# A change to a kernel

A Trainium2 kernel in raw Bass. Each change is traced through the code before it is run; then its result is given, and at the end why.

## The inputs

From the reference program:

~~~python
kernel_name = 'mk_gnn_resnorm_d4_gnn_r32_1004f0'
~~~

The reference program's inputs, by name, type and shape:

~~~text
x: float32 [10000, 512]
src: int32 [5000]
dst: int32 [5000]
edge_weight: float32 [5000]
L0_gnn_W_self: float32 [512, 512]
L0_gnn_b_self: float32 [512]
L0_gnn_W_neigh: float32 [512, 512]
L0_gnn_b_neigh: float32 [512]
L0_gnn_ln_gamma: float32 [512]
L0_gnn_ln_beta: float32 [512]
L1_gnn_self_w: float32 [512, 512]
L1_gnn_self_b: float32 [512]
L1_gnn_neigh_w: float32 [512, 512]
L1_gnn_neigh_b: float32 [512]
L2_gnn_weight: float32 [512, 512]
L3_gnn_W: float32 [512, 1536]
~~~

## The kernel

This version passes the check below. Parts that the changes do not touch are left out, as marked.

~~~python
from contextlib import ExitStack
import concourse.bass as bass
from concourse import mybir
F32 = mybir.dt.float32
F32R = mybir.dt.float32r
BF16 = mybir.dt.bfloat16
I32 = mybir.dt.int32
ALU = mybir.AluOpType
ACT = mybir.ActivationFunctionType
AX_X = mybir.AxisListType.X
P = 128
UNROLL = 4
class Tile:
    def __init__(self, loop, offset):
        self.loop, self.offset = loop, offset
        self.slot = offset % UNROLL
        self.half = offset % 2
    def times(self, size, add=0):
        if isinstance(self.loop, int):
            return self.offset * size + add
        return self.loop * (UNROLL * size) + (self.offset * size + add)
    def turn(self, size):
        whole = (self.offset // UNROLL + 1) * size
        return whole if isinstance(self.loop, int) else self.loop * size + whole
    def has(self, back):
        return not isinstance(self.loop, int) or self.offset >= back
class Count:
    def __init__(self, sem, per=1):
        self.sem, self.per, self.base = sem, per, 0
    def upto(self, tile, back=0):
        return tile.times(self.per, self.base + self.per * (1 - back))
    def all(self, n):
        return self.base + self.per * n
    def close(self, n):
        self.base += self.per * n
# ... lines 36 to 38 left out
    def sem(self, tile):
        return self.sems[tile.slot]
# ... lines 41 to 46 left out
def in_steps(eng, n, stages):
    deepest = max(lag for lag, _ in stages)
    first = -(-(deepest + UNROLL) // UNROLL)
    last = n // UNROLL
    def straight(steps):
        for s in steps:
            for lag, stage in stages:
                if 0 <= s - lag < n:
                    stage(Tile(0, s - lag))
    if last - first < 2:
        straight(range(n + deepest))
        return
    straight(range(first * UNROLL))
    with eng.Fori(first, last) as i:
        for j in range(UNROLL):
            for lag, stage in stages:
                stage(Tile(i, j - lag))
    straight(range(last * UNROLL, n + deepest))
def build(nc, x, src, dst, edge_weight, w_self0, b_self0, w_neigh0, b_neigh0, gamma, beta,
# ... lines 66 to 73 left out
    ET = -(-E // P)
    EP = ET * P
    ER = E // ET
    HEADS = 8
    FH = D // HEADS
    PAD_NODE = NT * P - 1
    NOWHERE = 4 * EP
# ... lines 81 to 83 left out
    assert ER * ET == E and ER <= P and PAD_NODE >= N and D == DC * P and NT <= P and NT * P < 32768
    assert PAIRS == ET - 1 and 0 < PAIR_REST <= P
# ... lines 86 to 91 left out
    with ctx:
        def sb(name, shape, dt, where=ctx):
            return where.enter_context(nc.sbuf_tensor(name, shape, dt))
        def pb(name, shape, dt, where):
            return where.enter_context(nc.psum_tensor(name, shape, dt))
        def sem(name):
            return ctx.enter_context(nc.semaphore(name))
# ... lines 99 to 120 left out
        class WeightSplit:
            def __init__(self, where, jobs, landed=None):
                self.jobs = jobs
                self.chunks_before = DC * weights_split[0]
                self.landed = landed or weight_landed
                self.landed_value = 16 * len(jobs) if landed else 16 * (weights_loaded[0] + len(jobs))
                weights_loaded[0] += 0 if landed else len(jobs)
                self.stage = sb(f"w_stage_{weights_split[0]}", [P, len(jobs), DC, D], F32, where)
                weights_split[0] += len(jobs)
            def load(self, sp):
                for k, (w, _) in enumerate(self.jobs):
                    sp.dma_start(self.stage[:, k], w.rearrange("(c p) n -> p c n", p=P)).then_inc(self.landed, 16)
            def high_chunk(self, act, n):
                k, c = divmod(n, DC)
                act.wait_ge(self.landed, self.landed_value)
                nc.scalar.activation(w_hi[self.jobs[k][1]][:, c], self.stage[:, k, c], ACT.Copy)\
                    .then_inc(weight_hi_done, 1)
            def low_chunk(self, dve, n):
                k, c = divmod(n, DC)
                slot = self.jobs[k][1]
# ... lines 141 to 143 left out
            def high(self, act):
                for n in range(DC * len(self.jobs)):
                    self.high_chunk(act, n)
            def low(self, dve):
                for n in range(DC * len(self.jobs)):
                    self.low_chunk(dve, n)
            def early(self, chunk, eng):
                def stage(t):
                    if isinstance(t.loop, int) and t.offset < DC * len(self.jobs):
                        chunk(eng, t.offset)
                return stage
        with ExitStack() as ph:
# ... lines 156 to 168 left out
            ident_b = sb("ident_b", [P, P], BF16, ph)
            earlier = sb("earlier", [P, P], F32, ph)
            below = sb("below", [P, P], F32, ph)
# ... lines 172 to 178 stand in the diff
            base = sb("base", [P, P], F32, ph)
            empty = sb("empty", [P, P], F32, ph)
            last_pos = sb("last_pos", [P, P], F32, ph)
            table = sb("table", [P, 2, 2 * P], F32, ph)
# ... lines 183 to 189 left out
            back = sb("back", [ET, P + 2, 4], F32, ph)
            same_t = sb("same_t", [ET, P], BF16, ph)
            src_t = sb("src_t", [ET, P], F32, ph)
# ... lines 193 to 199 stand in the diff
            HOT_TILES = 10
            assert ET % HOT_TILES == 0
            edges_in = sem("edges_in")
            src_all_in = sem("src_all_in")
            src_all_done = sem("src_all_done")
            edge_clear = sem("edge_clear")
            iotas = sem("iotas")
# ... lines 207 to 214 stand in the diff
            offsets_mm = sem("offsets_mm")
            nodes_mm = sem("nodes_mm")
            table_done = Count(sem("table_done"))
# ... lines 218 to 233 left out
            def _(sp):
# ... lines 235 to 239 left out
                first_weights.load(sp)
# ... lines 241 to 246 left out
                for t in range(0, ET, 8):
                    sp.dma_start(back[t:t + 8], bass.AP(records.tensor, 4 * P * t, [[4 * P, 8], [1, 4 * (P + 2)]])
# ... lines 249 to 253 left out
                sp.dma_start(sorted_src_row[:, 0:1], guard[:, 0:1]).then_inc(rows_out, 16)
                sp.wait_ge(rows_out, 48)
                sp.dma_start(same_run[:], same_run_row[0, :].partition_broadcast(P)).then_inc(rows_in, 16)
            @block.gpsimd
# ... lines 258 to 263 stand in the diff
                    pool.wait_ge(rank_summed.sem, rank_summed.upto(t))
                    pool.wait_ge(rec_copied.sem, rec_copied.upto(t))
                    pool.sem_inc(pool_steps, 1)
                    nc.gpsimd.indirect_dma_start(
                        records, bass.IndirectOffsetOnAxis(ap=cur_rank[:, t.slot:t.slot + 1], axis=0),
                        cur_rec[:, t.slot, :], None).then_inc(scattered.sem(t), 16)
# ... lines 270 to 275 stand in the diff
                    if t.has(2):
                        act.wait_ge(looked.sem, looked.upto(t, 2))
                    nc.scalar.activation(hot_hi_t[:, t.half, :], p_hot[t.half][:], ACT.Copy).then_inc(hot_copied.sem, 1)
                def copy_rec(t):
# ... lines 280 to 282 left out
                    nc.scalar.activation(cur_rec[:, t.slot, :].unsqueeze(1), rec[:, bass.ds(t.times(1), 1), :],
                                         ACT.Copy).then_inc(rec_copied.sem, 1)
                in_steps(act, ET, [(0, copy_hot), (3, copy_rec)])
            @block.vector
            def _(dve):
                links = [0]
                def link(ins):
                    links[0] += 1
                    ins.then_inc(chain, 1)
                    dve.wait_ge(chain, links[0])
# ... lines 293 to 295 left out
                nc.vector.memset(guard[:], -1.0).then_inc(edge_clear, 1)
                nc.vector.memset(src_all[:, E:EP], float(PAD_NODE))
                nc.vector.memset(ones_row[:], 1.0)
# ... lines 299 to 305 stand in the diff
                nc.vector.tensor_scalar(ident[:], iota[:], iota_part[:, 0:1], None, ALU.is_equal)
                nc.vector.tensor_scalar(ident_b[:], iota[:], iota_part[:, 0:1], None, ALU.is_equal).then_inc(consts, 1)
                nc.vector.tensor_scalar(earlier[:], iota[:], iota_part[:, 0:1], None, ALU.is_lt)
# ... lines 309 to 314 left out
                link(nc.vector.tensor_scalar(lo_i[:], edge_ints[:, 0, :], P - 1, None, ALU.bitwise_and))
                nc.vector.tensor_copy(hi_of[:], hi_i[:])
                link(nc.vector.tensor_copy(lo_of[:], lo_i[:]))
                for t in range(0, ET, HOT_TILES):
                    for hot, part in ((hot_lo, lo_of), (hot_hi, hi_of)):
                        last = nc.vector.tensor_tensor(
                            hot[:, t * P:(t + HOT_TILES) * P].rearrange("p (t j) -> p t j", j=P),
# ... lines 322 to 336 stand in the diff
                dve.wait_ge(offsets_mm, 1)
                nc.vector.tensor_scalar(row_offset[:], p_misc[:, 0:1], 1.0, None, ALU.add)
                nc.vector.tensor_scalar(row_offset1[:], p_misc[:, 0:1], -1.0, None, ALU.add)
                link(nc.vector.tensor_scalar(empty[:], total, 0.0, float(NOWHERE), ALU.is_equal, ALU.mult))
                nc.vector.scalar_tensor_tensor(last_pos[:], prefix[:], row_offset1[:, 0:1], empty[:], ALU.add, ALU.add)\
                    .then_inc(last_pos_done, 1)
                nc.vector.tensor_copy(table[:, 0, P:2 * P], total)
                nc.vector.tensor_copy(table[:, 1, P:2 * P], total)
                link(nc.vector.scalar_tensor_tensor(base[:], prefix[:], row_offset[:, 0:1], total, ALU.add, ALU.subtract))
# ... lines 346 to 352 stand in the diff
                    same = src_all[:].rearrange("p (q t) -> p q t", t=ET)[:, :, column]
                    if t.has(1):
                        dve.wait_ge(ranked.sem, ranked.upto(t, 1))
                    nc.vector.scalar_tensor_tensor(junk[:, 0, :], same.rearrange("p q o -> p (q o)"), rec[:, column, 0],
                                                   earlier[:], ALU.is_equal, ALU.mult, accum_out=rank_b[:, column])
                    at = bass.ds(t.times(P), P)
                    dve.wait_ge(looked.sem, looked.upto(t))
                    nc.vector.scalar_tensor_tensor(junk[:, 1, :], p_look[t.half][:, 0:P], 1.0, hot_lo[:, at],
                                                   ALU.mult, ALU.mult, accum_out=rank_a[:, column])
                    nc.vector.scalar_tensor_tensor(junk[:, 2, :], p_look[t.half][:, P:2 * P], 1.0, hot_lo[:, at],
                                                   ALU.mult, ALU.mult, accum_out=rec[:, column, 3])\
                        .then_inc(ranked.sem, 1)
                def sum_rank(t):
                    column = bass.ds(t.times(1), 1)
# ... lines 367 to 369 left out
                    nc.vector.tensor_tensor(cur_rank[:, t.slot:t.slot + 1], rank_a[:, column], rank_b[:, column], ALU.add)\
                        .then_inc(rank_summed.sem, 1)
                dve.wait_ge(src_all_done, 1)
                in_steps(dve, ET, [(0, make_table), (3, sum_rank), (2, rank)])
# ... lines 374 to 380 left out
                for f in range(3):
                    last = nc.vector.tensor_copy(col_t[:, f, :], back[:, 1:P + 1, f + 1])
                link(nc.vector.tensor_tensor(same_next[:], back[:, 2:P + 2, 0], back[:, 1:P + 1, 0], ALU.is_equal))
                last = nc.vector.scalar_tensor_tensor(last_t[:], same_next[:], float(NOWHERE), back[:, 1:P + 1, 0],
                                                      ALU.mult, ALU.add)
                last.then_inc(rows_ready, 1)
# ... lines 387 to 390 left out
                nc.vector.tensor_copy(dst_idx[:], p_misc[:, 256 + ET:256 + 2 * ET])
                nc.vector.tensor_copy(weight_at[:], p_misc[:, 256 + 2 * ET:256 + 3 * ET])
                link(nc.vector.tensor_scalar(invdeg_at[:], p_misc[:, 256 + 3 * ET:256 + 4 * ET], 1.0, None, ALU.max))
# ... lines 394 to 409 stand in the diff
                    .then_inc(offsets_mm, 1)
                def turn(t):
                    pe.wait_ge(consts, 2)
                    if t.has(2):
                        pe.wait_ge(hot_copied.sem, hot_copied.upto(t, 2))
                    nc.tensor.transpose(p_hot[t.half][:], hot_hi[:, bass.ds(t.times(P), P)], ident_b[:])\
                        .then_inc(hot_turned.sem, 1)
                def look(t):
# ... lines 418 to 421 left out
                    nc.tensor.matmul(p_look[t.half][:], hot_hi_t[:, t.half, :], table[:, t.half, :],
                                     start=True, stop=True).then_inc(looked.sem, 1)
                in_steps(pe, ET, [(0, turn), (1, look)])
# ... lines 425 to 427 left out
                for f, rows in enumerate((src_t[:], col_t[:, 0, :], col_t[:, 1, :], col_t[:, 2, :], last_t[:])):
                    last = nc.tensor.transpose(p_misc[:, 256 + f * ET:256 + (f + 1) * ET], rows, ident[0:ET, 0:ET])
                last.then_inc(cols_mm, 1)
# ... lines 431 to 481 left out
        SUM, NEG_MEAN, SQUARES, STD, RSTD, SHIFT = 0, 1, 2, 3, 6, 9
        STATS = 12
        def norm_steps(norm, y, y_ready, stats, junk, target, target_free, width=1):
            def column(t, k, w=1):
                return stats[:, t.slot, k:k + w]
            def mean(eng, t):
                eng.wait_ge(y_ready.sem, y_ready.upto(t))
                eng.tensor_tensor(column(t, NEG_MEAN), column(t, SUM), mean_factor[:], ALU.mult)\
# ... lines 490 to 494 left out
            def std(act, t):
                act.wait_ge(norm.squares.sem, norm.squares.upto(t))
                for k, (factor, _) in enumerate(NESTED_VARIANCE[:width]):
                    last = nc.scalar.activation(column(t, STD + k), column(t, SQUARES), ACT.Sqrt,
                                                bias=var_term[:, k:k + 1], scale=factor / D)
                last.then_inc(norm.std.sem, 1)
# ... lines 501 to 503 left out
            def shift(eng, t):
                eng.wait_ge(norm.rstd.sem, norm.rstd.upto(t))
                if width == 1:
                    shifted = eng.tensor_tensor(column(t, SHIFT), column(t, RSTD), column(t, NEG_MEAN), ALU.mult)
                else:
                    shifted = eng.tensor_scalar(column(t, SHIFT, width), column(t, RSTD, width), column(t, NEG_MEAN),
                                                None, ALU.mult)
# ... lines 511 to 518 left out
        def pick_index(eng, t, picked, cur, indices):
            eng.tensor_copy(cur[:, t.slot:t.slot + 1], indices[:, bass.ds(t.times(1), 1)])\
# ... lines 521 to 524 left out
        def gather_rows(to, x_dram, cur, t, landed):
            nc.gpsimd.indirect_dma_start(to[:, t.slot, :], None, x_dram,
                                         bass.IndirectOffsetOnAxis(ap=cur[:, t.slot:t.slot + 1], axis=0))\
                .then_inc(landed.sem(t), 16)
        def scatter_steps(norm, cur, done, y_dram):
# ... lines 530 to 533 left out
            def scatter(t):
                nc.gpsimd.wait_ge(norm.applied.sem, norm.applied.upto(t))
                index_ready(nc.gpsimd, t, last_picked)
                nc.gpsimd.indirect_dma_start(
                    y_dram, bass.IndirectOffsetOnAxis(ap=cur[:, t.slot:t.slot + 1], axis=0),
                    done[:, t.slot, :], None, bounds_check=N - 1, oob_is_err=False).then_inc(rows_scattered.sem(t), 16)
            return pick_last, scatter
        def split_product(bank, hi, lo, slot, w_cols=slice(None)):
            for c in range(DC):
                for a, w in ((hi, w_hi), (hi, w_lo), (lo, w_hi)):
                    last = nc.tensor.matmul(bank, a[:, c, :], w[slot][:, c, w_cols],
# ... lines 545 to 551 stand in the diff
            hi = sb(f"edge_hi{layer}", [P, UNROLL, DC, P], F32R, ph)
            lo = sb(f"edge_lo{layer}", [P, UNROLL, DC, P], F32R, ph)
            rows = sb(f"rows{layer}", [P, UNROLL, D], F32, ph)
            bias_in = sb(f"bias_in_e{layer}", [P, 2, D], F32, ph)
            bias = sb(f"bias_e{layer}", [P, D], F32, ph)
            turned_bank = [pb(f"pt_e{layer}{k}", [P, DC, P], F32, ph) for k in range(2)]
            sums = sb(f"sums{layer}", [P, UNROLL, DC, P], F32, ph)
            product_bank = [pb(f"pp_e{layer}{k}", [P, D], F32, ph) for k in range(2)]
            if to_nodes:
                own = sb(f"own{layer}", [P, UNROLL, D], F32, ph)
                cur_own = sb(f"cur_own{layer}", [P, UNROLL], I32, ph)
                cur_last = sb(f"cur_last{layer}", [P, UNROLL], I32, ph)
                y = sb(f"y{layer}", [P, UNROLL, D], F32, ph)
                junk = sb(f"junk_e{layer}", [P, 2, D], F32, ph)
                stats = sb(f"stats{layer}", [P, UNROLL, STATS], F32, ph)
# ... lines 567 to 570 left out
                pick_last, scatter = scatter_steps(norm_outer, cur_last, rows, y_dram)
            weights = WeightSplit(ph, jobs)
            late_weights = WeightSplit(ph, late_jobs, sem("late_weight_landed")) if late_jobs else None
# ... lines 574 to 582 stand in the diff
                    sp.dma_start(neigh_rows[EP:EP + 1, :], fill).then_inc(fill_stored.sem, 16)
                def store(t):
# ... lines 585 to 592 stand in the diff
            def gpsimd(pool):
                def pick_neighbour(t):
                    if t.has(UNROLL):
                        pool.wait_ge(turned.sem, turned.upto(t, UNROLL))
                    pick_index(pool, t, index_picked, cur, dst_idx)
                def gather(t):
                    index_ready(pool, t, index_picked)
                    gather_rows(e, x_dram, cur, t, gathered)
                def gather_own(t):
# ... lines 602 to 604 left out
                    gather_rows(own, x_dram, cur_own, t, gathered2)
                if to_nodes:
                    in_steps(pool, ET, [(0, pick_neighbour), (4, gather_own), (0, gather), (10, scatter)])
                else:
                    in_steps(pool, ET, [(0, pick_neighbour), (0, gather)])
            def scalar(act):
                def weigh(t):
                    act.wait_ge(gathered.sem(t), gathered.landed(t))
                    nc.scalar.activation(e[:, t.slot, :], e[:, t.slot, :], ACT.Copy,
                                         scale=weight_at[:, bass.ds(t.times(1), 1)]).then_inc(scaled.sem, 1)
                def high(t):
                    act.wait_ge(summed.sem, summed.upto(t))
# ... lines 617 to 623 stand in the diff
                    stages += [(6, norm("squares", act)), (6, norm("std", act)), (8, norm("apply", act))]
                in_steps(act, ET, stages)
                if late_jobs:
                    act.wait_ge(product_done.sem, product_done.all(ET))
                    late_weights.high(act)
            def vector(dve):
                if biases:
                    dve.wait_ge(consts_in.sem, consts_in.all(len(biases)))
                    nc.vector.tensor_tensor(bias[:], bias_in[:, 0, :], bias_in[:, 1, :], ALU.add)\
                        .then_inc(consts_made.sem, 1)
                if layer == 0:
                    dve.wait_ge(rows_in, 16)
                def run_sums(t):
# ... lines 637 to 642 left out
                    for c in range(DC):
                        start = sums[:, (t.slot - 1) % UNROLL, c, P - 1:P] if t.has(1) else 0.0
                        last = nc.vector.tensor_tensor_scan(
                            sums[:, t.slot, c, :], same_run[:, bass.ds(t.times(P), P)],
                            turned_bank[t.half][:, c, :], start, ALU.mult, ALU.add)
                    last.then_inc(summed.sem, 1)
# ... lines 649 to 654 left out
                def rows_out(t):
# ... lines 656 to 658 left out
                    if not t.has(1):
                        dve.wait_ge(consts_made.sem, consts_made.all(1))
                    factor = invdeg_at[:, bass.ds(t.times(1), 1)] if by_degree else 1.0
                    nc.vector.scalar_tensor_tensor(rows[:, t.slot, :], product_bank[t.half][:], factor, bias[:],
                                                   ALU.mult, ALU.add).then_inc(rows_done.sem, 1)
                def residual(t):
# ... lines 665 to 668 left out
                    nc.vector.scalar_tensor_tensor(
                        y[:, t.slot, :], product_bank[t.half][:], 1.0, own[:, t.slot, :], ALU.mult, ALU.add,
                        accum_out=stats[:, t.slot, SUM:SUM + 1]).then_inc(y_done.sem, 1)
                def pick_own(t):
                    if t.has(UNROLL):
                        dve.wait_ge(gathered2.sem(t), gathered2.landed(t, 1))
                    pick_index(dve, t, own_picked, cur_own, src_idx)
# ... lines 676 to 685 stand in the diff
                def turn(t):
                    if by_weight:
                        pe.wait_ge(scaled.sem, scaled.upto(t))
# ... lines 689 to 692 left out
                    for c in range(DC):
                        last = nc.tensor.transpose(turned_bank[t.half][:, c, :], e[:, t.slot, c * P:(c + 1) * P],
                                                   ident[:])
                    last.then_inc(turned.sem, 1)
                def product(t):
                    pe.wait_ge(low_done.sem, low_done.upto(t))
                    if t.has(2):
                        reader = y_done if to_nodes else rows_done
# ... lines 701 to 703 left out
                in_steps(pe, ET, [(0, turn), (3, product)])
            def close():
                for count in (index_picked, turned, summed, high_done, low_done, product_done):
                    count.close(ET)
                for ring in (gathered, rows_scattered if to_nodes else rows_stored):
# ... lines 709 to 711 left out
                if biases:
                    consts_in.close(len(biases))
                    consts_made.close(1)
                    fill_stored.close(1)
                if to_nodes:
# ... lines 717 to 723 left out
        def node_programs(ph, layer, x_dram, y_drams, slot, jobs):
            inner = layer == 0
            nested = not inner
            xs = sb(f"x{layer}", [P, UNROLL, D], F32, ph)
            g = sb(f"g{layer}", [P, UNROLL, D], F32, ph)
            cur = sb(f"cur_n{layer}", [P, UNROLL], I32, ph)
            hi = sb(f"x_hi{layer}", [P, 2, DC, P], F32R, ph)
            lo = sb(f"x_lo{layer}", [P, 2, DC, P], F32R, ph)
            y = sb(f"y{layer}", [P, UNROLL, D], F32, ph)
            done = [sb(f"done{layer}{k}", [P, UNROLL, D], F32, ph) for k in range(len(y_drams))]
            junk = sb(f"junk_n{layer}", [P, 2, D], F32, ph)
            stats = sb(f"stats{layer}", [P, UNROLL, STATS], F32, ph)
            gamma_beta = sb(f"gamma_beta{layer}", [P, 2, D], F32, ph)
            turned_bank = [pb(f"pt_n{layer}{k}", [P, DC, P], F32, ph) for k in range(2)]
            product_bank = [pb(f"pp_n{layer}{k}", [P, D], F32, ph) for k in range(2)]
# ... lines 739 to 743 left out
            weights = WeightSplit(ph, jobs)
# ... lines 745 to 755 left out
            def load(sp, t):
                if t.has(UNROLL):
                    sp.wait_ge(y_done.sem, y_done.upto(t, UNROLL))
                    if inner:
                        sp.wait_ge(x_plus_beta.sem, x_plus_beta.upto(t, UNROLL))
                n = NREST if isinstance(t.loop, int) and t.offset == NT - 1 else P
                sp.dma_start(xs[0:n, t.slot, :], x_dram[bass.ds(t.times(P), n), :])\
                    .then_inc(x_landed.sem(t), 16)
            def load_first(sp):
                for k, b in enumerate(rows_in):
                    sp.dma_start(gamma_beta[:, k, :], b.partition_broadcast(P)).then_inc(node_consts_in.sem, 16)
                for n in range(UNROLL):
                    load(sp, Tile(0, n))
            def sync(sp):
                def load_next(t):
                    if t.has(UNROLL):
                        load(sp, t)
                def store(t):
                    n = NREST if isinstance(t.loop, int) and t.offset == NT - 1 else P
                    for k, y_dram in enumerate(y_drams):
                        applied = (norm_outer.applied, applied_twice)[k]
                        sp.wait_ge(applied.sem, applied.upto(t))
                        sp.dma_start(y_dram[bass.ds(t.times(P), n), :], done[k][0:n, t.slot, :])\
                            .then_inc(stores[k].sem(t), 16)
                def load_weights(t):
                    if isinstance(t.loop, int) and t.offset == 0:
                        weights.load(sp)
                in_steps(sp, NT, [(0, load_next), (3, load_weights), (11 if inner else 7, store)])
                for ring in stores:
                    for s, v in ring.used(NT):
                        sp.wait_ge(s, v)
            def gpsimd(pool):
                for s, v in rows_stored.used(ET):
                    pool.wait_ge(s, v)
                pool.wait_ge(fill_stored.sem, fill_stored.all(1))
# ... lines 791 to 796 left out
                def add_beta(t):
# ... lines 798 to 800 left out
                    nc.gpsimd.tensor_tensor(xb[:, t.slot, :], xs[:, t.slot, :], gamma_beta[:, 1, :], ALU.add)\
                        .then_inc(x_plus_beta.sem, 1)
                def apply_twice(t):
# ... lines 804 to 807 left out
                    nc.gpsimd.tensor_scalar(done[1][:, t.slot, :], y[:, t.slot, :],
                                            stats[:, t.slot, RSTD + 1:RSTD + 2], stats[:, t.slot, SHIFT + 1:SHIFT + 2],
                                            ALU.mult, ALU.add).then_inc(applied_twice.sem, 1)
# ... lines 811 to 815 left out
            def scalar(act):
                def high(t):
# ... lines 818 to 822 left out
                if inner:
                    stages = [(9, norm2("apply", act)), (0, high), (4, norm1("squares", act)),
                              (7, norm2("squares", act)), (4, norm1("std", act)), (7, norm2("std", act))]
                else:
                    stages = [(5, norm1("apply", act)), (0, high), (3, norm1("squares", act)),
                              (3, norm1("std", act))]
                def split_weights(t):
                    if isinstance(t.loop, int) and t.offset == 0:
                        act.wait_ge(product_done.sem, product_done.all(ET))
                    weights.early(weights.high_chunk, act)(t)
                in_steps(act, NT, stages + [(5, split_weights)])
            def vector(dve):
                if inner:
                    dve.wait_ge(node_consts_in.sem, node_consts_in.all(len(rows_in)))
# ... lines 837 to 842 left out
                def preact(t):
                    dve.wait_ge(node_product_done.sem, node_product_done.upto(t))
                    dve.wait_ge(node_gathered.sem(t), node_gathered.landed(t))
                    nc.vector.tensor_tensor(product_bank[t.half][:], product_bank[t.half][:], g[:, t.slot, :],
                                            ALU.add).then_inc(preact_done.sem, 1)
                def residual(t):
# ... lines 849 to 856 left out
                    nc.vector.scalar_tensor_tensor(
                        y[:, t.slot, :], product_bank[t.half][:], 0.0, xs[:, t.slot, :], ALU.max, ALU.add,
                        accum_out=stats[:, t.slot, SUM:SUM + 1]).then_inc(y_done.sem, 1)
                def center(t):
# ... lines 861 to 863 left out
                    nc.vector.scalar_tensor_tensor(centered[:, t.half, :], y[:, t.slot, :],
                                                   stats[:, t.slot, NEG_MEAN:NEG_MEAN + 1], gamma_beta[:, 0, :],
                                                   ALU.add, ALU.mult).then_inc(scaled_gamma.sem, 1)
                def outer(t):
# ... lines 868 to 872 left out
                    nc.vector.scalar_tensor_tensor(
                        y2[:, t.slot, :], centered[:, t.half, :], stats[:, t.slot, RSTD:RSTD + 1],
                        xb[:, t.slot, :], ALU.mult, ALU.add,
                        accum_out=stats2[:, t.slot, SUM:SUM + 1]).then_inc(y2_done.sem, 1)
                def ratio(t):
                    dve.wait_ge(norm_outer.rstd.sem, norm_outer.rstd.upto(t))
                    nc.vector.tensor_tensor(last_scale[:, bass.ds(t.times(1), 1)],
                                            stats[:, t.slot, STD + 1:STD + 2], stats[:, t.slot, RSTD + 2:RSTD + 3],
                                            ALU.mult).then_inc(ratio_done.sem, 1)
                if inner:
                    stages = [(8, norm2("rstd", dve)), (2, preact), (5, norm1("rstd", dve)), (0, low),
                              (4, center), (2, residual), (5, outer)]
                else:
                    stages = [(4, norm1("rstd", dve)), (2, preact), (4, norm1("shift", dve)), (2, residual),
                              (0, low), (4, ratio), (2, norm1("mean", dve))]
                in_steps(dve, NT, stages + [(6, weights.early(weights.low_chunk, dve))])
            def tensor(pe):
                def turn(t):
# ... lines 891 to 893 left out
                    for c in range(DC):
                        last = nc.tensor.transpose(turned_bank[t.half][:, c, :], xs[:, t.slot, c * P:(c + 1) * P],
                                                   ident[:])
                    last.then_inc(node_turned.sem, 1)
# ... lines 898 to 903 left out
                in_steps(pe, NT, [(0, turn), (1, product)])
# ... lines 905 to 919 left out
            return load_first, sync, gpsimd, scalar, vector, tensor, close
        def run_block(ph, *phases):
            block = ph.enter_context(nc.Block())
            @block.sync
            def _(sp):
                for sync, *_ in phases:
                    sync(sp)
            @block.gpsimd
            def _(pool):
                for _, gpsimd, *_ in phases:
                    gpsimd(pool)
            @block.scalar
            def _(act):
                for _, _, scalar, *_ in phases:
                    scalar(act)
            @block.vector
            def _(dve):
                for _, _, _, vector, *_ in phases:
                    vector(dve)
            @block.tensor
            def _(pe):
                for *_, tensor, _ in phases:
# ... lines 942 to 954 stand in the diff
            with ExitStack() as keep:
                neighbours = sb("neighbours", [P, ET, DC, P], F32, keep)
                scores = sb("scores", [P, ET * HEADS], F32, keep)
                exps = sb("exps", [P, ET * HEADS], F32, keep)
                score_edges(x_dram, y_dram, neighbours, scores)
                softmax_terms(scores, exps)
                weighted_sums(neighbours, exps, x_dram, y_dram)
        def score_edges(x_dram, y_dram, neighbours, scores):
            with ExitStack() as ph:
# ... lines 964 to 970 left out
                turned_bank = [[pb(f"pt_{side}{k}", [P, DC, P], F32, ph) for k in range(2)] for side in ("src", "dst")]
                banks = {n: [pb(f"p{n}{k}", [P, D], F32, ph) for k in range(2)] for n in "qk"}
# ... lines 973 to 981 left out
                def _(sp):
                    def rows_of(dram, t):
                        if isinstance(t.loop, int) and t.offset == PAIRS:
                            return dram[PAIRS * 2 * P:N, :], pair[0:PAIR_REST, t.slot, 0, :]
                        return (dram[bass.ds(t.times(2 * P), 2 * P), :].rearrange("(k p) d -> p k d", p=P),
                                pair[:, t.slot])
                    def load(t):
                        if t.has(UNROLL):
                            sp.wait_ge(out_stored.sem(t), out_stored.landed(t, 1))
                        rows, place = rows_of(x_dram, t)
                        sp.dma_start(place, rows).then_inc(x_landed.sem(t), 16)
                    def store(t):
                        sp.wait_ge(out_scaled.sem, out_scaled.upto(t))
                        rows, place = rows_of(y_dram, t)
                        sp.dma_start(rows, place).then_inc(out_stored.sem(t), 16)
                    in_steps(sp, ET, [(1, load), (3, store)])
# ... lines 998 to 1000 left out
                def _(pool):
                    def gather(t):
# ... lines 1003 to 1007 left out
                        for side in range(2):
                            gather_rows(e[side], x_dram, cur[side], t, landed[side])
                    in_steps(pool, ET, [(0, gather)])
                @block.scalar
                def _(act):
                    def high(t):
# ... lines 1014 to 1016 left out
                        for side in range(2):
                            last = nc.scalar.activation(hi[side][:, t.half], turned_bank[side][t.half][:], ACT.Copy)
                        last.then_inc(high_done.sem, 1)
                    def copy_q(t):
# ... lines 1021 to 1023 left out
                        nc.scalar.activation(q[:, t.half, :], banks["q"][t.half][:], ACT.Copy,
                                             scale=float(FH) ** -0.5).then_inc(q_copied.sem, 1)
                    def keep(t):
                        act.wait_ge(turned.sem, turned.upto(t))
                        nc.scalar.activation(neighbours[:, bass.ds(t.times(1), 1), :, :]
                                             .rearrange("p o c e -> p (o c) e"), turned_bank[1][t.half][:], ACT.Copy)\
                            .then_inc(kept.sem, 1)
                    in_steps(act, ET, [(0, keep), (0, high), (2, copy_q)])
                @block.vector
                def _(dve):
                    def low(t):
# ... lines 1035 to 1037 left out
                        for side in range(2):
                            last = nc.vector.tensor_tensor(lo[side][:, t.half], turned_bank[side][t.half][:],
                                                           hi[side][:, t.half].bitcast(F32), ALU.subtract)
                        last.then_inc(low_done.sem, 1)
                    def score(t):
# ... lines 1043 to 1046 left out
                        nc.vector.tensor_tensor(qk[:, t.half, :], banks["k"][t.half][:], q[:, t.half, :], ALU.mult)\
                            .then_inc(qk_done.sem, 1)
                        dve.wait_ge(qk_done.sem, qk_done.upto(t))
                        nc.vector.tensor_reduce(scores[:, bass.ds(t.times(HEADS), HEADS)],
                                                qk[:, t.half, :].rearrange("p (h f) -> p h f", h=HEADS),
                                                AX_X, ALU.add).then_inc(scored.sem, 1)
                    def last_norm(t):
                        dve.wait_ge(x_landed.sem(t), x_landed.landed(t))
                        for k in range(2):
                            if isinstance(t.loop, int) and t.offset == PAIRS and k == 1:
                                dve.sem_inc(out_scaled.sem, 1)
                                continue
                            nc.vector.tensor_scalar(pair[:, t.slot, k, :], pair[:, t.slot, k, :],
                                                    last_scale[:, bass.ds(t.times(2, k), 1)], None,
                                                    ALU.mult).then_inc(out_scaled.sem, 1)
                    in_steps(dve, ET, [(0, low), (2, score), (2, last_norm)])
                @block.tensor
                def _(pe):
                    def turn(t):
# ... lines 1066 to 1070 left out
                        for side in range(2):
                            for c in range(DC):
                                last = nc.tensor.transpose(turned_bank[side][t.half][:, c, :],
                                                           e[side][:, t.slot, c * P:(c + 1) * P], ident[:])
                        last.then_inc(turned.sem, 1)
# ... lines 1076 to 1090 left out
        def softmax_terms(scores, exps):
            with ExitStack() as ph:
# ... lines 1093 to 1113 left out
                def _(pe):
                    for n in range(GROUPS):
                        if n >= 2:
                            pe.wait_ge(heads_copied, n - 1)
                        for k in range(PER):
                            t = n * PER + k
                            last = nc.tensor.transpose(head_bank[n % 2][:, k * P:(k + 1) * P],
                                                       scores[:, t * HEADS:(t + 1) * HEADS], ident[:])
                        last.then_inc(heads_turned, 1)
                    for done, n in enumerate(reversed(range(GROUPS))):
                        pe.wait_ge(exp_done, done + 1)
                        for k in range(PER):
                            t = n * PER + k
                            last = nc.tensor.transpose(exp_bank[:, t * HEADS:(t + 1) * HEADS],
                                                       by_head[:, t * P:(t + 1) * P], ident[0:HEADS, 0:HEADS])
                    last.then_inc(exps_turned, 1)
# ... lines 1130 to 1140 left out
                def _(dve):
# ... lines 1142 to 1145 left out
                    for n in range(GROUPS):
# ... lines 1147 to 1149 left out
                        at = columns(n)
                        nc.vector.tensor_tensor_scan(most[:, at], penalty[:, at], by_head[:, at],
                                                     most[:, at.start - 1:at.start] if n else 0.0,
                                                     ALU.add, ALU.max).then_inc(most_so_far, 1)
                    dve.wait_ge(most_so_far, GROUPS)
                    for done, n in enumerate(reversed(range(GROUPS))):
                        at = columns(n)
                        if done:
                            dve.wait_ge(most_of_run, done)
                        nc.vector.tensor_tensor_scan(most[:, at][:, ::-1], penalty[:, at.start + 1:at.stop + 1][:, ::-1],
                                                     most[:, at][:, ::-1],
                                                     most[:, at.stop:at.stop + 1] if done else 0.0,
                                                     ALU.add, ALU.max).then_inc(most_of_run, 1)
# ... lines 1163 to 1171 left out
        def weighted_sums(neighbours, exps, x_dram, y_dram):
            with ExitStack() as ph:
# ... lines 1174 to 1229 left out
                def _(dve):
                    def match(t):
# ... lines 1232 to 1237 left out
                        nc.vector.tensor_scalar(carry[:, t.slot, :], mine, node_row[:, t.slot, 0:1],
                                                ident[:, P - 1:P], ALU.is_equal, ALU.mult).then_inc(matched.sem, 1)
# ... lines 1240 to 1245 left out
                    def weigh(t):
# ... lines 1247 to 1250 left out
                        nc.vector.tensor_tensor(ev[:, t.half, :].rearrange("p (h f) -> p h f", h=HEADS),
                                                value_bank[t.half][:].rearrange("p (h f) -> p h f", h=HEADS),
                                                terms, ALU.mult).then_inc(weighed.sem, 1)
# ... lines 1254 to 1309 left out
                def _(act):
# ... lines 1311 to 1319 left out
                    def high(t):
                        if t.has(2):
                            act.wait_ge(product_done.sem, product_done.upto(t, 2))
                        nc.scalar.activation(hi[:, t.half], neighbour(t), ACT.Copy).then_inc(high_done.sem, 1)
# ... lines 1324 to 1360 left out
~~~

## The check

Each version is built for the chip and then run in the instruction-level simulator with its race detector on. The run must end, and the outputs must be finite and agree with the reference within bounds. A version can fail by a data race, a semaphore race, a deadlock, NaN or inf, wrong values, a read of memory that it has not written, or a refusal by the build. The simulator fills memory that was never written with NaN and refuses most reads of bytes that still belong to an earlier tile.

## Change 1, to the kernel above

~~~diff
--- before.py
+++ after.py
@@ -172,7 +172,8 @@
             ones_row = sb("ones_row", [P, P], F32, ph)
             hot_lo = sb("hot_lo", [P, ET * P], BF16, ph)
             hot_hi = sb("hot_hi", [P, ET * P], BF16, ph)
-            hist = sb("hist", [P, (ET + 1) * P], F32, ph)
+            hist = sb("hist", [P, P, ET + 1], F32, ph)
+            tile_mask = sb("tile_mask", [P, P, ET + 1], BF16, ph)
             prefix = sb("prefix", [P, P], F32, ph)
             row_offset = sb("row_offset", [P, 1], F32, ph)
             row_offset1 = sb("row_offset1", [P, 1], F32, ph)
@@ -193,7 +194,7 @@
             same_next = sb("same_next", [ET, P], F32, ph)
             last_t = sb("last_t", [ET, P], F32, ph)
             col_t = sb("col_t", [ET, 3, P], F32, ph)
-            p_hist = [pb(f"p_hist{k}", [P, P], F32, ph) for k in range(2)]
+            p_hist = [pb(f"p_hist{k}", [P, 4 * P], F32, ph) for k in range(2)]
             p_hot = [pb(f"p_hot{k}", [P, P], BF16, ph) for k in range(2)]
             p_look = [pb(f"p_look{k}", [P, 2 * P], F32, ph) for k in range(2)]
             p_misc = pb("p_misc", [P, 512], F32, ph)
@@ -207,8 +208,12 @@
             consts = sem("consts")
             fields = sem("fields")
             hot_done = sem("hot_done")
-            hist_mm = Count(sem("hist_mm"))
-            hist_sum = Count(sem("hist_sum"))
+            HIST_TILES = 4
+            assert ET % HIST_TILES == 0
+            hist_mm = sem("hist_mm")
+            hist_copied = sem("hist_copied")
+            hist_sum = sem("hist_sum")
+            mask_made = sem("mask_made")
             chain = sem("prep_chain")
             prefix_done = sem("prefix_done")
             last_pos_done = sem("last_pos_done")
@@ -258,6 +263,9 @@
             def _(pool):
                 nc.gpsimd.iota(iota_i[:], [[1, P]], base=0, channel_multiplier=0).then_inc(iotas, 1)
                 nc.gpsimd.iota(iota_part_i[:], [[0, 1]], base=0, channel_multiplier=1).then_inc(iotas, 1)
+                nc.gpsimd.memset(tile_mask[:], 1.0).then_inc(mask_made, 1)
+                pool.wait_ge(mask_made, 1)
+                nc.gpsimd.memset(tile_mask[:, :, 0:1], 0.0).then_inc(mask_made, 1)
                 pool.wait_ge(src_all_in, 16)
                 nc.gpsimd.tensor_copy(src_all[:, 0:E], src_all_i[:]).then_inc(src_all_done, 1)
                 def scatter_records(t):
@@ -270,6 +278,12 @@
                 in_steps(pool, ET, [(0, scatter_records)])
             @block.scalar
             def _(act):
+                for group in range(ET // HIST_TILES):
+                    act.wait_ge(hist_mm, group + 1)
+                    at = group * HIST_TILES + 1
+                    nc.scalar.activation(hist[:, :, at:at + HIST_TILES],
+                                         p_hist[group % 2][:].rearrange("p (t j) -> p j t", j=P), ACT.Copy)\
+                        .then_inc(hist_copied, 1)
                 first_weights.high(act)
                 def copy_hot(t):
                     act.wait_ge(hot_turned.sem, hot_turned.upto(t))
@@ -299,7 +313,7 @@
                 nc.vector.memset(mean_factor[:], -1.0 / D)
                 for k, (_, term) in enumerate(NESTED_VARIANCE):
                     nc.vector.memset(var_term[:, k:k + 1], term)
-                link(nc.vector.memset(hist[:, 0:P], 0.0))
+                link(nc.vector.memset(hist[:, :, 0:1], 0.0))
                 dve.wait_ge(iotas, 2)
                 nc.vector.tensor_copy(iota[:], iota_i[:])
                 link(nc.vector.tensor_copy(iota_part[:], iota_part_i[:]))
@@ -322,15 +336,13 @@
                             iota[:].unsqueeze(1).to_broadcast([P, HOT_TILES, P]),
                             part[:, t:t + HOT_TILES].unsqueeze(2).to_broadcast([P, HOT_TILES, P]), ALU.is_equal)
                     last.then_inc(hot_done, 1)
-                def add_hist(t):
-                    dve.wait_ge(hist_mm.sem, hist_mm.upto(t))
-                    if t.has(1):
-                        dve.wait_ge(hist_sum.sem, hist_sum.upto(t, 1))
-                    nc.vector.tensor_tensor(hist[:, bass.ds(t.times(P, P), P)], p_hist[t.half][:],
-                                            hist[:, bass.ds(t.times(P), P)], ALU.add).then_inc(hist_sum.sem, 1)
-                in_steps(dve, ET, [(0, add_hist)])
-                total = hist[:, ET * P:(ET + 1) * P]
-                dve.wait_ge(hist_sum.sem, hist_sum.all(ET))
+                dve.wait_ge(mask_made, 2)
+                dve.wait_ge(hist_copied, ET // HIST_TILES)
+                by_tile = hist[:].rearrange("p j t -> p (j t)")
+                nc.vector.tensor_tensor_scan(by_tile, tile_mask[:].rearrange("p j t -> p (j t)"), by_tile, 0.0,
+                                             ALU.mult, ALU.add).then_inc(hist_sum, 1)
+                total = hist[:, :, ET:ET + 1].rearrange("p j o -> p (j o)")
+                dve.wait_ge(hist_sum, 1)
                 nc.vector.tensor_tensor_scan(prefix[:], ones_row[:], total, 0.0, ALU.mult, ALU.add)\
                     .then_inc(prefix_done, 1)
                 dve.wait_ge(prefix_done, 1)
@@ -346,7 +358,8 @@
                 def make_table(t):
                     if t.has(2):
                         dve.wait_ge(looked.sem, looked.upto(t, 2))
-                    nc.vector.tensor_tensor(table[:, t.half, 0:P], base[:], hist[:, bass.ds(t.times(P), P)],
+                    nc.vector.tensor_tensor(table[:, t.half, 0:P], base[:],
+                                            hist[:, :, bass.ds(t.times(1), 1)].rearrange("p j o -> p (j o)"),
                                             ALU.add).then_inc(table_done.sem, 1)
                 def rank(t):
                     column = bass.ds(t.times(1), 1)
@@ -394,16 +407,16 @@
                 nc.vector.reciprocal(invdeg_at[:], invdeg_at[:]).then_inc(cols_ready, 1)
             @block.tensor
             def _(pe):
-                def histogram(t):
-                    at = bass.ds(t.times(P), P)
-                    if isinstance(t.loop, int) and t.offset % HOT_TILES == 0:
-                        pe.wait_ge(hot_done, t.offset // HOT_TILES + 1)
-                    if t.has(2):
-                        pe.wait_ge(hist_sum.sem, hist_sum.upto(t, 2))
-                    nc.tensor.matmul(p_hist[t.half][:], hot_hi[:, at], hot_lo[:, at], start=True, stop=True)\
-                        .then_inc(hist_mm.sem, 1)
                 for t in range(ET):
-                    histogram(Tile(0, t))
+                    if t % HOT_TILES == 0:
+                        pe.wait_ge(hot_done, t // HOT_TILES + 1)
+                    group, k = divmod(t, HIST_TILES)
+                    if k == 0 and group >= 2:
+                        pe.wait_ge(hist_copied, group - 1)
+                    last = nc.tensor.matmul(p_hist[group % 2][:, k * P:(k + 1) * P], hot_hi[:, t * P:(t + 1) * P],
+                                            hot_lo[:, t * P:(t + 1) * P], start=True, stop=True)
+                    if k == HIST_TILES - 1:
+                        last.then_inc(hist_mm, 1)
                 pe.wait_ge(consts, 2)
                 pe.wait_ge(prefix_done, 1)
                 nc.tensor.matmul(p_misc[:, 0:1], below[:], prefix[:, P - 1:P], start=True, stop=True)\
@@ -545,7 +558,7 @@
                                             start=(c == 0 and a is hi and w is w_hi),
                                             stop=(c == DC - 1 and a is lo))
             return last
-        def edge_programs(ph, layer, x_dram, slot, biases, jobs, late_jobs=(), y_dram=None):
+        def edge_programs(ph, layer, x_dram, slot, biases, jobs, late_jobs=(), y_dram=None, load_first=None):
             by_weight, by_degree, to_nodes = layer == 2, layer == 0, y_dram is not None
             e = sb(f"e{layer}", [P, UNROLL, D], F32, ph)
             cur = sb(f"cur_e{layer}", [P, UNROLL], I32, ph)
@@ -574,9 +587,6 @@
             def sync(sp):
                 for k, b in enumerate(biases):
                     sp.dma_start(bias_in[:, k, :], b.partition_broadcast(P)).then_inc(consts_in.sem, 16)
-                weights.load(sp)
-                if late_jobs:
-                    late_weights.load(sp)
                 if biases:
                     sp.wait_ge(consts_made.sem, consts_made.all(1))
                     fill = bias_in[0:1, 0, :] if by_degree else bias[0:1, :]
@@ -585,8 +595,18 @@
                     sp.wait_ge(rows_done.sem, rows_done.upto(t))
                     sp.dma_start(neigh_rows[bass.ds(t.times(P), P), :], rows[:, t.slot, :])\
                         .then_inc(rows_stored.sem(t), 16)
-                if not to_nodes:
-                    in_steps(sp, ET, [(0, store)])
+                def load_weights(t):
+                    if isinstance(t.loop, int) and t.offset == 0:
+                        weights.load(sp)
+                        if late_jobs:
+                            late_weights.load(sp)
+                def prefetch(t):
+                    if isinstance(t.loop, int) and t.offset == 0:
+                        load_first(sp)
+                if to_nodes:
+                    load_weights(Tile(0, 0))
+                else:
+                    in_steps(sp, ET, [(0, store), (0, load_weights), (8, prefetch)])
                 if to_nodes:
                     for s, v in rows_scattered.used(ET):
                         sp.wait_ge(s, v)
@@ -617,7 +637,7 @@
                     if t.has(UNROLL):
                         act.wait_ge(product_done.sem, product_done.upto(t, UNROLL))
                     nc.scalar.activation(hi[:, t.slot], sums[:, t.slot], ACT.Copy).then_inc(high_done.sem, 1)
-                stages = [(2, high), (3, weights.early(weights.high_chunk, act))]
+                stages = [(2, high), (6, weights.early(weights.high_chunk, act))]
                 if by_weight:
                     stages = [(0, weigh)] + stages
                 if to_nodes:
@@ -676,10 +696,10 @@
                 if to_nodes:
                     in_steps(dve, ET, [(0, pick_own), (6, lambda t: pick_last(dve, t)), (7, norm("rstd", dve)), (5, residual), (7, norm("shift", dve)),
                                        (2, low), (5, norm("mean", dve)), (1, run_sums),
-                                       (4, weights.early(weights.low_chunk, dve))])
+                                       (7, weights.early(weights.low_chunk, dve))])
                 else:
                     in_steps(dve, ET, [(2, low), (4, rows_out), (1, run_sums),
-                                       (4, weights.early(weights.low_chunk, dve))])
+                                       (7, weights.early(weights.low_chunk, dve))])
                 if late_jobs:
                     late_weights.low(dve)
             def tensor(pe):
@@ -942,13 +962,10 @@
                     tensor(pe)
         def message_layer(layer, x_dram, edge_slot, biases, edge_jobs, y_drams, node_slot, node_jobs):
             with ExitStack() as ph:
-                edge_phase = edge_programs(ph, layer, x_dram, edge_slot, biases, edge_jobs)
+                edge_phase = edge_programs(ph, layer, x_dram, edge_slot, biases, edge_jobs,
+                                           load_first=lambda sp: load_first(sp))
                 load_first, *node_phase = node_programs(ph, layer, x_dram, y_drams, node_slot, node_jobs)
-                edge_sync = edge_phase[0]
-                def sync(sp):
-                    load_first(sp)
-                    edge_sync(sp)
-                run_block(ph, (sync, *edge_phase[1:]), node_phase)
+                run_block(ph, edge_phase, node_phase)
             edge_phase[-1]()
             node_phase[-1]()
         def attention(x_dram, y_dram):
~~~

### Trace

1. Hunks in order.
   - `hist` becomes `[P, P, ET + 1]`, with the same bytes and the node column outermost; `tile_mask` (bf16) is new.
   - Each `p_hist` bank grows to 512 fp32, which is 2048 bytes.
   - `hist_mm` and `hist_sum` become plain semaphores; `hist_copied` and `mask_made` are new.
   - Pool writes `tile_mask` with two memsets.
   - ACT copies four tiles at a time from `p_hist` into `hist`, before `first_weights.high`.
   - The DVE zeroes `hist[:, :, 0:1]`, and one scan replaces the `add_hist` steps.
   - `make_table` reads a strided column of `hist`.
   - PE writes four matmuls per bank.
   - `edge_programs` takes `load_first`; the weight loads move behind `store(0)`, and the prefetch goes to lag 8.
   - Lags of the weight split: ACT 3 to 6, DVE 4 to 7.
   - `message_layer` passes a lambda and drops its `sync` wrapper.

2. Value of ET. `p_misc[:, 256 + f * ET:256 + (f + 1) * ET]` with f up to 4 inside 512 columns gives ET ≤ 51. The asserts ask for multiples of 10 and 4, and the records load walks `range(0, ET, 8)` with groups of 8, so ET = 40 fits all of it. There are 10 groups. `tile_mask` takes 128·41·2 = 10496 bytes. The total of this scope is not printed, so no space sum can be formed.

3. PE against ACT on `p_hist`. Group 0 (t 0..3) and group 1 (t 4..7) run with no wait on `hist_copied`. Group 2 waits for `hist_copied` 1, so the copy of group 0 has left bank 0; group 9 waits for 8, the copy of group 7. ACT waits `group + 1` on `hist_mm`, which only the fourth matmul raises. Can the first three still be in flight? The Trainium skill (TensorE) states that MATMULs start and complete in program order, so they cannot. PE and ACT are therefore never in one bank at once.

4. Four `start=True` matmuls share one bank. Does the second destroy the first? By the skill's PSUM page `first_mm` clears bits over the bank, not data, and bytes that the matmul does not write stay readable. No group accumulates across matmuls here, so every 128-column block survives.

5. PE against `hot_done`. t = 0, 10, 20, 30 wait for 1, 2, 3, 4, one increment per DVE pass. Group 2 (t 8..11) straddles a boundary, and the wait at t = 10 sits between its matmuls. Each operand is written first.

6. ACT copy. The input `"p (t j) -> p j t"` is [P, 128, 4] with steps 1 and 128, and the output `hist[:, :, at:at + 4]` is [P, 128, 4] with step 41. For group 0, at = 1; for group 9, at = 37, covering columns 37..40. Columns 1..40 are all written, fp32 from PSUM to SBUF. Is this ordered after the memset of column 0? The memset is linked before the hot loop, and hot loop, `hot_done`, PE, `hist_mm`, ACT is a full chain.

7. Mask. Pool sets all ones, raises to 1, waits for 1, zeroes column 0 and raises to 2. The DVE waits for 2, so both memsets have landed. Each value of `mask_made` has one possible source.

8. Scan. The state is mask·state + hist along (j t), 5248 elements, with output and second input the same access pattern, each element read before its own write. At t = 0 of each j: 0·state + 0 = 0, with state finite. At t = k the result is the sum of tiles 0..k-1; at t = 40 it is the total. The old block `t` held the same exclusive sum, so `make_table`'s `hist[:, :, ds(t.times(1), 1)]` gets the same number. Both inputs are in SBUF from partition 0, and the output is fp32. `dve.wait_ge(hist_sum, 1)` precedes the reads of `total`, and `make_table` comes later still. Its dynamic single-column view has the same form as `same` in `rank`.

9. Could the new ACT copies block a cycle? ACT now reaches `first_weights.high` only after all `hist_mm`. A cycle would need the DVE to wait on `weight_hi_done` before finishing the hot tiles. No printed DVE line there does; where `first_weights.low` stands is left out. Pool's memsets wait on nothing from ACT.

10. Edge weight loads. SP step 0 now runs `store(0)`, which waits for `rows_done` 1, then `weights.load(sp)`. ACT blocks in chunk 0 at its step 6, after `high(4)`. Does `rows_out(0)` need anything of ACT past that point? `rows_out(0)` is in DVE step 4, behind `low(2)`, which needs `high(2)` at ACT step 4. It also needs `product(0)`, at PE step 3, which needs `low(0)`, hence `high(0)`. All lie before ACT step 6, so the load is issued. With the old lag of 3 ACT would have stopped before `high(2)`; the new lag answers that. DVE chunk 0 at step 7 waits for ACT's chunk 0 at step 6, and ACT's step 6 needs, besides that load, only `summed` of tile 4 (DVE step 5) and `product_done` of tile 0. No cycle.

11. Do the larger lags drop chunks? `early` acts only in straight steps. For a message layer the DVE's deepest lag was 4: first = 2, 8 steps, offsets 0..3. Now it is 7: first = 3, 12 steps, offsets 0..4. ACT went from 0..4 to 0..5. So at least as many chunks are covered as before. For `to_nodes` the DVE stays at deepest 7 with 12 steps, so offsets shrink from 0..7 to 0..4, and ACT from 0..8 to 0..5. A job list of at most five chunks is covered; one of six or more would lose a low chunk. D and that job list are left out, so this stays open as a risk.

12. `weight_landed` is shared between loads. The node loads come in the later node `sync`, after `store(39)`. That needs `rows_out(39)`, after the DVE's low chunks, after ACT's wait on the landed value. The edge loads have therefore landed before more are issued, and no other DMA can meet that wait.

13. Prefetch. SP's deepest lag is 8: first = 3, 12 straight steps, and step 8 runs `store(8)` then `load_first(sp)` once. `load` for tiles 0..3 has `has(UNROLL)` false, so it waits for nothing. The readers are node programs, which each engine runs after its edge program, behind `x_landed` and `node_consts_in`. The lambda looks `load_first` up when `run_block` runs, after the next statement has bound it. `edge_phase` is passed whole and unpacks as the old tuple did.

14. `to_nodes` calls `load_weights(Tile(0, 0))` with an int loop and offset 0, so both `weights` and `late_weights` load, ahead of the wait on `rows_scattered`. `load_first=None` is never called there.

15. Weighing. No printed line shows a race, a cycle or a wrong index. The riskiest new access is the scan over `hist`, closed by the waits `hist_copied` 10 and `mask_made` 2. What remains is the narrower chunk window of the `to_nodes` layer and the unseen SBUF total. The forecast is a pass.

Verdict before the run: it passes the check (chance of passing: 82 in 100).

### Result

The version passed the check.

## Why change 1 passed

A near version deadlocked:

~~~text
DeadlockException: Deadlock detected!
simulate(): machine quiescent with 14 timeline(s) still parked — deadlock:
  Core 0: DVE waits for ACT, ACT waits for SP, SP waits for DVE.
  The program has branches, so an instruction said to be still to come may never run.
  Core 0: DVE is stuck at I-2071 (EventSemaphore, just before kernel.py:673): high_done (Sem154) is 5 and must be >= 6. ACT I-1584 (Activation, kernel.py:639) would add 1, but comes 2 instructions after I-1581, where ACT is stuck; 70 more instructions would add to it.
[cut]
~~~

From that version to this one:

~~~diff
--- before.py
+++ after.py
@@ -963,6 +963,7 @@
         def message_layer(layer, x_dram, edge_slot, biases, edge_jobs, y_drams, node_slot, node_jobs):
             with ExitStack() as ph:
+                edge_phase = edge_programs(ph, layer, x_dram, edge_slot, biases, edge_jobs,
+                                           load_first=lambda sp: load_first(sp))
                 load_first, *node_phase = node_programs(ph, layer, x_dram, y_drams, node_slot, node_jobs)
-                edge_phase = edge_programs(ph, layer, x_dram, edge_slot, biases, edge_jobs, load_first=load_first)
                 run_block(ph, edge_phase, node_phase)
             edge_phase[-1]()
~~~

The riskiest spot is the order of the two builder calls in `message_layer`. `WeightSplit.__init__` fixes `self.landed_value = 16 * (weights_loaded[0] + len(jobs))` on the shared `weight_landed`, then adds its own jobs. Each phase's wait is therefore set by when it is built, and construction must follow the order in which SP issues the loads: edge, then node. That rule comes from the code.

The near version built `node_programs` first to obtain `load_first`. The edge value then also counted the node's weights, which SP issues only in the later node `sync`. ACT finished `high` of tiles 0 to 4 and stopped at chunk 0 in step 6, leaving `high_done` at 5. The `Activation` I-1584 named in the message is `high(5)` of step 7. DVE, likely in `low(5)`, needs 6. SP likely waits in `store(3)`: `rows_out(3)` comes after `low(5)` in DVE step 7. This is the cycle DVE, ACT, SP.

Here `edge_programs` is called first. `load_first=lambda sp: load_first(sp)` permits this, since the name is looked up only when SP's program is built, after the next statement binds it. The kernel before the change also built edge before node; its `sync` wrapper, run after both were built, called `load_first` ahead of `edge_sync`.

On a chip. No chip run of this version is shown, and a pass in the simulator leaves that open.

The trace in hindsight. The forecast was right, but the deciding point was never checked. Step 13 closes the lambda only as a name bound late, and step 12 argues that the loads land in order without computing `landed_value` from construction order. Step 10's cycle check (ACT step 6, DVE steps 4 and 7) is correct, and shows where the near version stuck.

The chunk windows of step 11 (0..4 and 0..5) hold. Step 2 inferred ET = 40 from the asserts and the record loop. Step 12 relied on the wait inside `low_chunk`, which is left out, and step 9 on the unseen place of `first_weights.low`. The pass settles, for this run, step 11's doubt about lost chunks and the SBUF space doubt.

To carry over. When builder calls are reordered or a callback is passed between phases, check any threshold computed at construction from a running count, such as `landed_value`: construction order must match the order in which the increments are issued.
